# Pass 1 of the two-layer graph kernel: the hi/lo split pipeline goes from whole chunks to half-chunk steps over the four-slot ring, with its semaphore counts restated

A Trainium2 kernel in raw Bass, reviewed for correctness before it was run.

## The reference

~~~python
import numpy as np
import jax
import jax.numpy as jnp
def _softmax(x, axis=-1):
    return jax.nn.softmax(x, axis=axis)
def _gelu(x):
    return jax.nn.gelu(x, approximate=True)
def _silu(x):
    return jax.nn.silu(x)
def _sigmoid(x):
    return jax.nn.sigmoid(x)
def _layernorm(x, axis=-1, eps=1e-05):
    m = jnp.mean(x, axis=axis, keepdims=True)
    v = jnp.var(x, axis=axis, keepdims=True)
    return (x - m) / jnp.sqrt(v + eps)
def _scatter_add(tgt, idx, src, axis=0):
    return tgt.at[idx].add(src)
def _segment_sum(src, seg, n):
    return jax.ops.segment_sum(src, seg, n)
kernel_name = 'mk_adj_resnorm_d2_adj_r2_18570c'
def setup_inputs(seed: int=0):
    np.random.seed(seed)
    _w = jnp.asarray
    def _rec_inputs():
        import jax
        import jax.numpy as jnp
        _gk = jax.random.key(seed)
        x = -0.0005207 + 1.001 * jax.random.normal(jax.random.fold_in(_gk, 1), (4096, 128), jnp.float32)
        _a = jax.random.bernoulli(jax.random.fold_in(_gk, 2), 0.00390625, (4096, 4096))
        _a = jnp.logical_or(_a, jnp.swapaxes(_a, -1, -2))
        _a = jnp.logical_or(_a, jnp.eye(4096, dtype=bool))
        _af = _a.astype(jnp.float32)
        _af = _af * jax.random.uniform(jax.random.fold_in(_gk, 3), (4096, 4096), jnp.float32, 0.05, 5.41998)
        adj = _af
        return (x, adj)
    x, adj = _rec_inputs()
    def _L0_gnn_setup():
        import jax, jax.numpy as jnp
        import numpy as np
        N = 4096
        C = 128
        key = jax.random.key(seed)
        k1, k2, k3 = jax.random.split(key, 3)
        x = jax.random.normal(k1, (N, C), dtype=jnp.float32)
        evals = jax.random.uniform(k2, (N,), dtype=jnp.float32)
        evecs = jax.random.normal(k3, (N, N), dtype=jnp.float32)
        t = jnp.ones((1,), dtype=jnp.float32)
        return {'x': x, 'evals': evals, 'evecs': evecs, 't': t}
    _L0_gnn_all = _L0_gnn_setup()
    _L0_gnn_in = {k: v for k, v in _L0_gnn_all.items() if k in ('evals', 't')}
    del _L0_gnn_all
    def _L1_gnn_setup():
        import jax, jax.numpy as jnp
        import numpy as np
        key = jax.random.key(seed)
        k1, k2, k3, k4 = jax.random.split(key, 4)
        N, H = (4096, 128)
        inputs = jax.random.normal(k1, (N, H), dtype=jnp.float32)
        adj = jax.random.uniform(k2, (N, N), dtype=jnp.float32)
        W = jax.random.normal(k3, (H, H), dtype=jnp.float32)
        b = jax.random.normal(k4, (H,), dtype=jnpp.float32) if False else jax.random.normal(k4, (H,), dtype=jnp.float32)
        return {'inputs': inputs, 'adj': adj, 'W': W, 'b': b}
    _L1_gnn_all = _L1_gnn_setup()
    _L1_gnn_in = {k: v for k, v in _L1_gnn_all.items() if k in ('W', 'b')}
    del _L1_gnn_all
    return {'x': x, 'adj': adj, 'L0_gnn_evals': _L0_gnn_in['evals'], 'L0_gnn_t': _L0_gnn_in['t'], 'L1_gnn_W': _L1_gnn_in['W'], 'L1_gnn_b': _L1_gnn_in['b']}
def reference(x, adj, L0_gnn_evals, L0_gnn_t, L1_gnn_W, L1_gnn_b):
    import jax
    import jax.numpy as jnp
    def _L0_gnn_ref(x, evals, evecs, t):
        import jax, jax.numpy as jnp
        import numpy as np
        N = 4096
        C = 128
        t_eff = jnp.clip(t[0], 1e-08, None)
        x_spec = jnp.einsum('nk,nc->kc', evecs, x)
        coefs = jnp.exp(-evals * t_eff)[:, None]
        out = jnp.einsum('nk,kc->nc', evecs, coefs * x_spec)
        return out
    def _L1_gnn_ref(inputs, adj, W, b):
        import jax, jax.numpy as jnp
        import numpy as np
        N = adj.shape[0]
        adj_hat = adj + jnp.eye(N, dtype=adj.dtype)
        deg = jnp.sum(adj_hat, axis=1, keepdims=True)
        adj_norm = adj_hat / deg
        pre_sup = inputs @ W
        out = adj_norm @ pre_sup + b
        return jnp.tanh(out)
    x = _layernorm(x + _L0_gnn_ref(x, L0_gnn_evals, adj, L0_gnn_t), axis=-1)
    x = _layernorm(x + _L1_gnn_ref(x, adj, L1_gnn_W, L1_gnn_b), axis=-1)
    return x
_drawn_inputs = setup_inputs
def setup_inputs(seed=0):
    import zlib
    import numpy as np
    out = dict(_drawn_inputs(seed))
    spreads = {}
    factors = {}
    for name, (base, spread) in spreads.items():
        noise = np.random.default_rng([zlib.crc32(name.encode()), seed]).standard_normal(out[name].shape)
        drawn = base * np.exp(spread * noise) if base else spread * noise
        out[name] = jnp.asarray(drawn.astype(out[name].dtype))
    for name, factor in factors.items():
        out[name] = (out[name] * factor).astype(out[name].dtype)
    return out
~~~

## The kernel before

This version passed the check below.

~~~python
import concourse.bass as bass
from concourse import mybir
from contextlib import ExitStack
def spectral_then_graph_conv(nc, x, adj, evals, t, W, b, out):
    f32 = mybir.dt.float32
    f32r = mybir.dt.float32r
    ALU = mybir.AluOpType
    ACT = mybir.ActivationFunctionType
    P = 128
    N, C = x.shape
    assert C == P and N % (4 * P) == 0
    R = 4
    CW = 512
    NG = N // (R * P)
    NK = N // CW
    JB = CW // P
    PAIRS = 2 * NK
    RING = 4
    LAG = 2
    LAST = NG - 1
    EPS = 1e-5
    assert NG == NK and NG % 2 == 0
    ORDER = {2: list(range(NK)), 3: [*range(1, NK), 0]}
    AT_ACC, AT_TURN, AT_SUM = 2, 4, 5
    AT_X1T, AT_X1T_OUT, AT_P, AT_P_OUT = 10, 11, 12, 13
    AT_TANH, AT_STATS3, AT_STORE = 8, 10, 15
    adj_v = adj.rearrange("(g r p) (k w) -> g k p r w", r=R, p=P, w=CW)
    x_v = x.rearrange("(j p) c -> p j c", p=P)
    out_v = out.rearrange("(g r p) c -> g p r c", r=R, p=P)
    ctx = ExitStack()
    with ctx:
        def sb(name, shape, dt=f32):
            return ctx.enter_context(nc.sbuf_tensor(name, shape, dt))
        def sem(name):
            return ctx.enter_context(nc.semaphore(name))
        raw = sb("raw", [P, NK, R, CW])
        hi = sb("hi", [P, RING, 2 * CW], f32r)
        lo = sb("lo", [P, RING, 2 * CW], f32r)
        x_sb = sb("x_sb", [P, NG, R * C])
        xg_hi = sb("xg_hi", [P, 2, R * C], f32r)
        xg_lo = sb("xg_lo", [P, 2, R * C], f32r)
        s_hi = sb("s_hi", [P, N // P * C], f32r)
        s_lo = sb("s_lo", [P, N // P * C], f32r)
        p_hi = sb("p_hi", [P, NG, R * C], f32r)
        p_lo = sb("p_lo", [P, NG, R * C], f32r)
        stage = sb("stage", [P, 2, CW])
        x1_g = sb("x1_g", [P, R * C])
        h_g = sb("h_g", [P, R * C])
        th_g = sb("th_g", [P, R * C])
        y_g = sb("y_g", [P, R * C])
        o_g = sb("o_g", [P, R * C])
        ident = sb("ident", [P, P])
        w_sb = sb("w_sb", [P, C])
        b_bc = sb("b_bc", [P, C])
        ev = sb("ev", [N // P, P])
        t_bc = sb("t_bc", [N // P, 1])
        neg_t = sb("neg_t", [N // P, 1])
        ex = sb("ex", [N // P, P])
        coef = sb("coef", [P, N // P])
        rsum = sb("rsum", [P, NG, R * NK])
        deg = sb("deg", [P, R])
        deg1 = sb("deg1", [P, R])
        rdeg = sb("rdeg", [P, R])
        stats = sb("stats", [P, R, 6])
        msum, mdif, m2, mean, between, var = (sb(n, [P, R]) for n in ("msum", "mdif", "m2", "mean", "between", "var"))
        cen_g = sb("cen_g", [P, R * C])
        eps_sb = sb("eps_sb", [P, R])
        veps = sb("veps", [P, R])
        rstd = sb("rstd", [P, R])
        mhalf = sb("mhalf", [P, R])
        ps = ctx.enter_context(nc.psum_tensor("ps", [P, 8, CW], f32))
        acc = ps[:, 4:6, :]
        bank_a = ps[:, 6, :]
        bank_b = ps[:, 7, :]
        raw_in = [sem(f"raw_in{k}") for k in range(NK)]
        x_in, x_rest_in, w_in, b_in, ev_in, t_in = map(sem, ("x_in", "x_rest_in", "w_in", "b_in", "ev_in", "t_in"))
        stored = sem("stored")
        ident0, ident_ready = sem("ident0"), sem("ident_ready")
        mhalf_ready, eps_ready = sem("mhalf_ready"), sem("eps_ready")
        negt_ready, exp_ready, coefT_done, coef_ready = map(sem, ("negt_ready", "exp_ready", "coefT_done", "coef_ready"))
        xhi_ready, x_ready = sem("xhi_ready"), sem("x_ready")
        hi1_ready, lo1_ready, mm1_done = sem("hi1_ready"), sem("lo1_ready"), sem("mm1_done")
        spec_out, sT_done, shi_ready, s_ready = map(sem, ("spec_out", "sT_done", "shi_ready", "s_ready"))
        turned, hi_ready, lo_ready, mm_done = map(sem, ("turned", "hi_ready", "lo_ready", "mm_done"))
        acc_out, accT_done = sem("acc_out"), sem("accT_done")
        sum2, st2, halves2, betw2, mv2, ve2, cen2, rs2, x1_ready, x1_kept = map(
            sem, ("sum2", "st2", "halves2", "betw2", "mv2", "ve2", "cen2", "rs2", "x1_ready", "x1_kept"))
        x1T_done, x1T_ready, xw_done, phi_ready, p_ready = map(sem, ("x1T_done", "x1T_ready", "xw_done", "phi_ready", "p_ready"))
        sum3, sum3b, deg_s, deg1_s, rdeg_s, pre3, tanh_ready, y_ready = map(
            sem, ("sum3", "sum3b", "deg_s", "deg1_s", "rdeg_s", "pre3", "tanh_ready", "y_ready"))
        st3, halves3, betw3, mv3, ve3, cen3, rs3, out_ready = map(
            sem, ("st3", "halves3", "betw3", "mv3", "ve3", "cen3", "rs3", "out_ready"))
        block = ctx.enter_context(nc.Block())
        def group(which, e):
            return LAST - e if which == 2 else e - NG
        def loads(which, e):
            return e + NG if which == 2 else e + NG - 1
        def run_visits(eng, visit):
            visit(2, 0, None)
            with eng.Fori(1, NG) as e:
                visit(2, e, 2)
            visit(3, NG, 2)
            with eng.Fori(NG + 1, 2 * NG) as e:
                visit(3, e, 3)
        @block.sync
        def _(sp):
            def load(g, k, freed=None, count=None):
                if freed is not None:
                    sp.compute_val(adj_v[g, k].offset * 4)
                    sp.wait_ge(freed, count)
                sp.dma_start(raw[:, k], adj_v[g, k]).then_inc(raw_in[k], 16)
            sp.dma_start(x_sb[:, 0, :].rearrange("p (j c) -> p j c", c=C), x_v[:, 0:R, :]).then_inc(x_in, 16)
            load(0, 0)
            load(0, 1)
            sp.dma_start(x_sb[:, 1:NG, :].rearrange("p g (j c) -> p (g j) c", c=C),
                         x_v[:, R:N // P, :]).then_inc(x_rest_in, 16)
            for k in range(2, NK):
                load(0, k)
            with sp.Fori(1, NG) as v:
                for k in range(NK):
                    load(v, k, lo1_ready, (v - 1) * NK + (k + 1))
            with sp.Fori(1, NG) as e:
                for k in range(NK):
                    load(group(2, e), k, turned, (e - 1) * PAIRS + (2 * k + 2))
            with sp.Fori(NG + 1, 2 * NG) as e:
                for n, k in enumerate(ORDER[3]):
                    load(group(3, e), k, turned, (e - 1) * PAIRS + (2 * n + 2))
        @block.gpsimd
        def _(pool):
            nc.gpsimd.memset(ident[:, :], 0.0).then_inc(ident0, 1)
            pool.wait_ge(ident0, 1)
            nc.gpsimd.affine_select(out=ident[:, :], in_=ident[:, :], compare_op=ALU.not_equal, fill=1.0,
                                    base=0, pattern=[[-1, P]], channel_multiplier=1).then_inc(ident_ready, 1)
            nc.gpsimd.memset(mhalf[:, :], -0.5).then_inc(mhalf_ready, 1)
            pool.wait_ge(mhalf_ready, 1)
            nc.gpsimd.memset(eps_sb[:, :], EPS).then_inc(eps_ready, 1)
            pool.wait_ge(eps_ready, 1)
            def by_row(a):
                return a.unsqueeze(2).to_broadcast([P, R, C])
            def blocks(a):
                return a.rearrange("p (r c) -> p r c", c=C)
            def normalise(src, n, mv_sem, ve_sem, rs_sem, cen_sem):
                pool.wait_ge(mv_sem, n + 1)
                nc.gpsimd.tensor_tensor(veps[:, :], var[:, :], eps_sb[:, :], ALU.add).then_inc(ve_sem, 1)
                nc.gpsimd.tensor_tensor(blocks(cen_g[:, :]), blocks(src[:, :]), by_row(mean[:, :]),
                                        ALU.subtract).then_inc(cen_sem, 1)
                pool.wait_ge(ve_sem, n + 1)
                nc.gpsimd.tensor_tensor(rstd[:, :], veps[:, :], mhalf[:, :], ALU.pow).then_inc(rs_sem, 1)
                pool.wait_ge(cen_sem, n + 1)
                pool.wait_ge(rs_sem, n + 1)
            def scaled(dst):
                return nc.gpsimd.tensor_tensor(blocks(dst), blocks(cen_g[:, :]), by_row(rstd[:, :]), ALU.mult)
            def end2(n, g):
                if not isinstance(g, int):
                    pool.compute_val(x_sb[:, g, :].offset)
                normalise(h_g, n, mv2, ve2, rs2, cen2)
                scaled(x_sb[:, g, :]).then_inc(x1_kept, 1)
                scaled(x1_g[:, :]).then_inc(x1_ready, 1)
            def end3(n, g):
                pool.wait_ge(x1_kept, NG)
                pool.wait_ge(tanh_ready, n + 1)
                nc.gpsimd.tensor_tensor(y_g[:, :], x_sb[:, g, :], th_g[:, :], ALU.add).then_inc(y_ready, 1)
                normalise(y_g, n, mv3, ve3, rs3, cen3)
                if not (isinstance(n, int) and n == 0):
                    pool.wait_ge(stored, 16 * n)
                scaled(o_g[:, :]).then_inc(out_ready, 1)
            with pool.Fori(0, NG) as n:
                end2(n, LAST - n)
            end3(0, 0)
            with pool.Fori(1, NG) as n:
                end3(n, n)
        @block.scalar
        def _(act):
            act.dma_start(ev[:, :], evals.rearrange("(j p) -> j p", p=P)).then_inc(ev_in, 16)
            act.dma_start(t_bc[:, :], t.rearrange("(a n) -> a n", a=1).to_broadcast([N // P, 1])).then_inc(t_in, 16)
            act.dma_start(w_sb[:, :], W).then_inc(w_in, 16)
            act.dma_start(b_bc[:, :], b.rearrange("(a n) -> a n", a=1).to_broadcast([P, C])).then_inc(b_in, 16)
            act.wait_ge(ev_in, 16)
            act.wait_ge(negt_ready, 1)
            nc.scalar.activation(ex[:, :], ev[:, :], ACT.Exp, scale=neg_t[:, 0:1]).then_inc(exp_ready, 1)
            def split_x(v, par):
                if isinstance(v, int) and v == 0:
                    act.wait_ge(x_in, 16)
                else:
                    act.wait_ge(x_rest_in, 16)
                nc.scalar.activation(xg_hi[:, par, :], x_sb[:, v, :], ACT.Copy).then_inc(xhi_ready, 1)
            def chunk1(v, k):
                s = k % 2
                act.wait_ge(raw_in[k], 16 * v + 16)
                if not (isinstance(v, int) and v == 0 and k < 2):
                    act.wait_ge(mm1_done, NK * v + (k - 1))
                for r in range(R):
                    last = nc.scalar.activation(hi[:, 2 * s + r // 2, (r % 2) * CW:(r % 2 + 1) * CW],
                                                raw[:, k, r, :], ACT.Copy,
                                                accum_out=rsum[:, v, r * NK + k:r * NK + k + 1])
                last.then_inc(hi1_ready, 1)
            def visit1(v, par):
                for k in range(NK):
                    chunk1(v, k)
                    if k == NK // 2:
                        split_x(v + 1, 1 - par)
            split_x(0, 0)
            visit1(0, 0)
            with act.Fori(0, (NG - 2) // 2) as d:
                visit1(2 * d + 1, 1)
                visit1(2 * d + 2, 0)
            for i in range(NK + 4):
                if i < NK:
                    chunk1(LAST, i)
                if 0 <= (k := i - 2) < NK:
                    act.wait_ge(mm1_done, NK * LAST + k + 1)
                    if k >= 2:
                        act.wait_ge(sT_done, k - 1)
                    nc.scalar.activation(stage[:, k % 2, :], ps[:, k, :], ACT.Copy).then_inc(spec_out, 1)
                if 0 <= (k := i - 4) < NK:
                    act.wait_ge(sT_done, k + 1)
                    if k == 0:
                        act.wait_ge(coef_ready, 1)
                    for jj in range(JB):
                        j = k * JB + jj
                        last = nc.scalar.activation(s_hi[:, j * C:(j + 1) * C], ps[:, k, jj * C:(jj + 1) * C],
                                                    ACT.Copy, scale=coef[:, j:j + 1])
                    last.then_inc(shi_ready, 1)
            def acc_to_stage(e):
                act.wait_ge(mm_done, (e + 1) * PAIRS)
                nc.scalar.activation(stage[:, 0, :], acc[:, e % 2, :], ACT.Copy).then_inc(acc_out, 1)
            def ending(which, e, q):
                if q == AT_ACC:
                    acc_to_stage(e)
                if which == 2:
                    n, g = e, group(2, e)
                    if q == AT_X1T_OUT:
                        act.wait_ge(x1T_done, n + 1)
                        nc.scalar.activation(stage[:, 1, :], bank_b, ACT.Copy).then_inc(x1T_ready, 1)
                    if q == AT_P_OUT:
                        act.wait_ge(xw_done, n + 1)
                        nc.scalar.activation(p_hi[:, g, :], bank_a, ACT.Copy).then_inc(phi_ready, 1)
                if which == 3:
                    n, g = e - NG, group(3, e)
                    if q == AT_TANH:
                        act.wait_ge(pre3, n + 1)
                        nc.scalar.activation(th_g[:, :], h_g[:, :], ACT.Tanh).then_inc(tanh_ready, 1)
                    if q == AT_STORE:
                        act.wait_ge(out_ready, n + 1)
                        act.dma_start(out_v[g], o_g[:, :].rearrange("p (r c) -> p r c", c=C)).then_inc(stored, 16)
            def visit(which, e, before):
                for q in range(PAIRS):
                    act.wait_ge(turned, e * PAIRS + q + 1)
                    if before or q >= RING:
                        act.wait_ge(mm_done, e * PAIRS + (q - RING + 1))
                    nc.scalar.activation(hi[:, q % RING, :], ps[:, 2 * (q % 2):2 * (q % 2) + 2, :], ACT.Copy)\
                        .then_inc(hi_ready, 1)
                    if before:
                        ending(before, e - 1, q)
            run_visits(act, visit)
            for q in range(PAIRS):
                ending(3, 2 * NG - 1, q)
            act.wait_ge(stored, 16 * NG)
        @block.vector
        def _(dve):
            dve.wait_ge(t_in, 16)
            nc.vector.tensor_scalar(neg_t[:, :], t_bc[:, :], 1e-8, -1.0, ALU.max, ALU.mult).then_inc(negt_ready, 1)
            def split_x(v, par):
                dve.wait_ge(xhi_ready, v + 1)
                nc.vector.tensor_tensor(xg_lo[:, par, :], x_sb[:, v, :], xg_hi[:, par, :].bitcast(f32),
                                        ALU.subtract).then_inc(x_ready, 1)
            def chunk1(v, k):
                s = k % 2
                dve.wait_ge(hi1_ready, NK * v + k + 1)
                nc.vector.tensor_tensor(lo[:, 2 * s:2 * s + 2, :].rearrange("p a n -> p (a n)"),
                                        raw[:, k, :, :].rearrange("p r n -> p (r n)"),
                                        hi[:, 2 * s:2 * s + 2, :].rearrange("p a n -> p (a n)").bitcast(f32),
                                        ALU.subtract).then_inc(lo1_ready, 1)
            def visit1(v, par):
                for k in range(NK):
                    chunk1(v, k)
                    if k == NK // 2:
                        split_x(v + 1, 1 - par)
            split_x(0, 0)
            chunk1(0, 0)
            dve.wait_ge(coefT_done, 1)
            nc.vector.tensor_copy(coef[:, :], ps[:, NK - 1, 0:N // P]).then_inc(coef_ready, 1)
            for k in range(1, NK):
                chunk1(0, k)
            split_x(1, 1)
            with dve.Fori(0, (NG - 2) // 2) as d:
                visit1(2 * d + 1, 1)
                visit1(2 * d + 2, 0)
            for i in range(NK + 4):
                if i < NK:
                    chunk1(LAST, i)
                if 0 <= (k := i - 4) < NK:
                    dve.wait_ge(shi_ready, k + 1)
                    for jj in range(JB):
                        j = k * JB + jj
                        last = nc.vector.scalar_tensor_tensor(
                            out=s_lo[:, j * C:(j + 1) * C], in0=ps[:, k, jj * C:(jj + 1) * C],
                            scalar=coef[:, j:j + 1], in1=s_hi[:, j * C:(j + 1) * C].bitcast(f32),
                            op0=ALU.mult, op1=ALU.subtract)
                    last.then_inc(s_ready, 1)
            g_before = [None]
            def layer_stats(src, ready, n, st, halves, betw, done):
                dve.wait_ge(ready, n + 1)
                for r in range(R):
                    last = nc.vector.bn_stats(stats[:, r, :], src[:, r * C:(r + 1) * C])
                last.then_inc(st, 1)
                dve.wait_ge(st, n + 1)
                even, odd = stats[:, :, 0:3], stats[:, :, 3:6]
                nc.vector.tensor_tensor(msum[:, :], even[:, :, 1], odd[:, :, 1], ALU.add)
                nc.vector.tensor_tensor(mdif[:, :], even[:, :, 1], odd[:, :, 1], ALU.subtract)
                nc.vector.tensor_tensor(m2[:, :], even[:, :, 2], odd[:, :, 2], ALU.add).then_inc(halves, 1)
                dve.wait_ge(halves, n + 1)
                nc.vector.tensor_scalar(mean[:, :], msum[:, :], 0.5, None, ALU.mult)
                nc.vector.scalar_tensor_tensor(out=between[:, :], in0=mdif[:, :], scalar=0.25, in1=mdif[:, :],
                                               op0=ALU.mult, op1=ALU.mult).then_inc(betw, 1)
                dve.wait_ge(betw, n + 1)
                nc.vector.scalar_tensor_tensor(out=var[:, :], in0=m2[:, :], scalar=1.0 / C, in1=between[:, :],
                                               op0=ALU.mult, op1=ALU.add).then_inc(done, 1)
            def ending(which, e, q):
                if which == 2:
                    n, g = e, g_before[0]
                    if q == AT_SUM:
                        dve.wait_ge(accT_done, e + 1)
                        nc.vector.tensor_tensor(h_g[:, :], bank_a, x_sb[:, g, :], ALU.add).then_inc(sum2, 1)
                        layer_stats(h_g, sum2, n, st2, halves2, betw2, mv2)
                    if q == AT_P_OUT:
                        dve.wait_ge(phi_ready, n + 1)
                        nc.vector.tensor_tensor(p_lo[:, g, :], bank_a, p_hi[:, g, :].bitcast(f32),
                                                ALU.subtract).then_inc(p_ready, 1)
                if which == 3:
                    n, g = e - NG, g_before[0]
                    if q == AT_SUM:
                        dve.wait_ge(accT_done, e + 1)
                        nc.vector.tensor_tensor(h_g[:, :], bank_a, p_hi[:, g, :].bitcast(f32), ALU.add)\
                            .then_inc(sum3, 1)
                        nc.vector.tensor_reduce(deg[:, :], rsum[:, g, :].rearrange("p (r k) -> p r k", k=NK),
                                                mybir.AxisListType.X, ALU.add).then_inc(deg_s, 1)
                        dve.wait_ge(sum3, n + 1)
                        nc.vector.tensor_tensor(h_g[:, :], h_g[:, :], p_lo[:, g, :].bitcast(f32), ALU.add)\
                            .then_inc(sum3b, 1)
                        dve.wait_ge(deg_s, n + 1)
                        nc.vector.tensor_scalar_add(deg1[:, :], deg[:, :], 1.0).then_inc(deg1_s, 1)
                        dve.wait_ge(deg1_s, n + 1)
                        nc.vector.reciprocal(rdeg[:, :], deg1[:, :]).then_inc(rdeg_s, 1)
                        dve.wait_ge(sum3b, n + 1)
                        dve.wait_ge(rdeg_s, n + 1)
                        for r in range(R):
                            last = nc.vector.scalar_tensor_tensor(
                                out=h_g[:, r * C:(r + 1) * C], in0=h_g[:, r * C:(r + 1) * C],
                                scalar=rdeg[:, r:r + 1], in1=b_bc[:, :], op0=ALU.mult, op1=ALU.add)
                        last.then_inc(pre3, 1)
                    if q == AT_STATS3:
                        layer_stats(y_g, y_ready, n, st3, halves3, betw3, mv3)
            def visit(which, e, before):
                if before:
                    g_before[0] = group(before, e - 1)
                    if not isinstance(e, int):
                        dve.compute_val(x_sb[:, g_before[0], :].offset)
                for q in range(PAIRS):
                    dve.wait_ge(hi_ready, e * PAIRS + q + 1)
                    nc.vector.tensor_tensor(lo[:, q % RING, :],
                                            ps[:, 2 * (q % 2):2 * (q % 2) + 2, :].rearrange("p a n -> p (a n)"),
                                            hi[:, q % RING, :].bitcast(f32), ALU.subtract).then_inc(lo_ready, 1)
                    if before:
                        ending(before, e - 1, q)
            dve.wait_ge(x_rest_in, 16)
            dve.wait_ge(b_in, 16)
            run_visits(dve, visit)
            g_before[0] = LAST
            for q in range(PAIRS):
                ending(3, 2 * NG - 1, q)
        @block.tensor
        def _(pe):
            pe.wait_ge(ident_ready, 1)
            pe.wait_ge(exp_ready, 1)
            nc.tensor.transpose(ps[:, NK - 1, 0:N // P], ex[:, :], ident[0:N // P, 0:N // P]).then_inc(coefT_done, 1)
            def chunk1(v, k, par, first, final):
                pe.wait_ge(lo1_ready, NK * v + k + 1)
                s = k % 2
                for r in range(R):
                    xh, xl = (a[:, par, r * C:(r + 1) * C] for a in (xg_hi, xg_lo))
                    ah, al = (a[:, 2 * s + r // 2, (r % 2) * CW:(r % 2 + 1) * CW] for a in (hi, lo))
                    nc.tensor.matmul(ps[:, k, :], xh, ah, start=first and r == 0, stop=False)
                    nc.tensor.matmul(ps[:, k, :], xh, al, start=False, stop=False)
                    last = nc.tensor.matmul(ps[:, k, :], xl, ah, start=False, stop=final and r == R - 1)
                last.then_inc(mm1_done, 1)
            def visit1(v, par, first=False):
                pe.wait_ge(x_ready, v + 1)
                for k in range(NK):
                    if first and k == NK - 1:
                        pe.wait_ge(coef_ready, 1)
                    chunk1(v, k, par, first, False)
            visit1(0, 0, first=True)
            with pe.Fori(0, (NG - 2) // 2) as d:
                visit1(2 * d + 1, 1)
                visit1(2 * d + 2, 0)
            pe.wait_ge(x_ready, NG)
            for i in range(NK + 2):
                if i < NK:
                    chunk1(LAST, i, 1, False, True)
                if 0 <= (k := i - 2) < NK:
                    pe.wait_ge(spec_out, k + 1)
                    for jj in range(JB):
                        last = nc.tensor.transpose(ps[:, k, jj * C:(jj + 1) * C],
                                                   stage[:, k % 2, jj * P:(jj + 1) * P], ident[:, :])
                    last.then_inc(sT_done, 1)
            def turn(which, e, q):
                k = ORDER[which][q // 2]
                if q % 2 == 0:
                    pe.wait_ge(raw_in[k], loads(which, e) * 16)
                for jj in range(2):
                    cols = (2 * (q % 2) + jj) * P
                    for r in range(R):
                        last = nc.tensor.transpose(ps[:, 2 * (q % 2) + jj, r * P:(r + 1) * P],
                                                   raw[:, k, r, cols:cols + P], ident[:, :])
                last.then_inc(turned, 1)
            def products(which, e, q):
                k = ORDER[which][q // 2]
                v_hi, v_lo = (s_hi, s_lo) if which == 2 else \
                    (a[:, :, :].rearrange("p g n -> p (g n)") for a in (p_hi, p_lo))
                out_t = acc[:, e % 2, :]
                for jj in range(2):
                    j = k * JB + 2 * (q % 2) + jj
                    vh, vl = (a[:, j * C:(j + 1) * C] for a in (v_hi, v_lo))
                    ah, al = (a[:, q % RING, jj * CW:(jj + 1) * CW] for a in (hi, lo))
                    nc.tensor.matmul(out_t, vh, ah, start=q == 0 and jj == 0, stop=False)
                    nc.tensor.matmul(out_t, vh, al, start=False, stop=False)
                    last = nc.tensor.matmul(out_t, vl, ah, start=False, stop=q == PAIRS - 1 and jj == 1)
                last.then_inc(mm_done, 1)
            def ending(which, e, q):
                if q == AT_TURN:
                    pe.wait_ge(acc_out, e + 1)
                    for r in range(R):
                        last = nc.tensor.transpose(bank_a[:, r * C:(r + 1) * C], stage[:, 0, r * P:(r + 1) * P],
                                                   ident[:, :])
                    last.then_inc(accT_done, 1)
                if which == 2 and q == AT_X1T:
                    pe.wait_ge(x1_ready, e + 1)
                    for r in range(R):
                        last = nc.tensor.transpose(bank_b[:, r * P:(r + 1) * P], x1_g[:, r * C:(r + 1) * C],
                                                   ident[:, :])
                    last.then_inc(x1T_done, 1)
                if which == 2 and q == AT_P:
                    pe.wait_ge(x1T_ready, e + 1)
                    pe.wait_ge(sum2, e + 1)
                    for r in range(R):
                        last = nc.tensor.matmul(bank_a[:, r * C:(r + 1) * C], stage[:, 1, r * P:(r + 1) * P],
                                                w_sb[:, :], start=True, stop=True)
                    last.then_inc(xw_done, 1)
            def visit(which, e, before):
                for q in range(PAIRS):
                    if before or q >= LAG:
                        pe.wait_ge(lo_ready, e * PAIRS + (q - LAG + 1))
                    elif q < LAG:
                        pe.wait_ge(s_ready, 2 * q + 2)
                    turn(which, e, q)
                    if q >= LAG:
                        k = ORDER[which][(q - LAG) // 2]
                        if q == LAG:
                            if not before:
                                pe.wait_ge(s_ready, 5)
                            if which == 3 and before == 2:
                                pe.wait_ge(p_ready, NG - 1)
                        if not before and (q - LAG) % 2 == 0:
                            pe.wait_ge(s_ready, k + 1)
                        products(which, e, q - LAG)
                    elif before:
                        if which == 3 and q == 0 and before == 3:
                            pe.wait_ge(p_ready, NG)
                        products(before, e - 1, PAIRS + q - LAG)
                    if before:
                        ending(before, e - 1, q)
            pe.wait_ge(w_in, 16)
            run_visits(pe, visit)
            for q in range(PAIRS):
                if q < LAG:
                    pe.wait_ge(lo_ready, 2 * NG * PAIRS + (q - LAG + 1))
                    products(3, 2 * NG - 1, PAIRS + q - LAG)
                ending(3, 2 * NG - 1, q)
_INS = ['x', 'adj', 'L0_gnn_evals', 'L0_gnn_t', 'L1_gnn_W', 'L1_gnn_b']
def kernel(**inputs):
    import numpy as _np
    import concourse.bacc as _bacc
    from concourse import mybir as _mybir
    from concourse.bass_utils import run_bass_kernel_spmd as _run
    nc = _bacc.Bacc("TRN2", target_bir_lowering=False, num_devices=1)
    arrays, args = {}, []
    for name in _INS:
        a = _np.ascontiguousarray(inputs[name])
        arrays[f"in_{name}_dram"] = a
        args.append(nc.dram_tensor(f"in_{name}_dram", a.shape, _mybir.dt.from_np(a.dtype), kind="ExternalInput").ap())
    shape = arrays["in_x_dram"].shape
    args.append(nc.dram_tensor("out_0_dram", shape, _mybir.dt.float32, kind="ExternalOutput").ap())
    spectral_then_graph_conv(nc, *args)
    r = _run(nc, [arrays], core_ids=[0])
    return r.results[0]["out_0_dram"]
~~~

## The change

Pass 1 streams `adj` in [128, 4, 512] chunks, splits each into float32r `hi` and `lo` parts on ScalarE and VectorE, and accumulates `xᵀ·adj` into eight PSUM banks. The change hands the ring over one slot at a time: each chunk becomes two halves of two row blocks, and `hi1_ready`, `lo1_ready` and `mm1_done` advance once per half. VectorE can start after two activations and TensorE after half a chunk, so the three engines overlap more tightly. Pass 1 then uses the same `q % RING` scheme and `PAIRS`-per-visit counting as the later passes.

~~~diff
--- before.py
+++ after.py
@@ -117,9 +117,9 @@
             for k in range(2, NK):
                 load(0, k)
             with sp.Fori(1, NG) as v:
                 for k in range(NK):
-                    load(v, k, lo1_ready, (v - 1) * NK + (k + 1))
+                    load(v, k, lo1_ready, (v - 1) * PAIRS + (2 * k + 2))
             with sp.Fori(1, NG) as e:
                 for k in range(NK):
                     load(group(2, e), k, turned, (e - 1) * PAIRS + (2 * k + 2))
             with sp.Fori(NG + 1, 2 * NG) as e:
@@ -184,17 +184,18 @@
                 else:
                     act.wait_ge(x_rest_in, 16)
                 nc.scalar.activation(xg_hi[:, par, :], x_sb[:, v, :], ACT.Copy).then_inc(xhi_ready, 1)
             def chunk1(v, k):
-                s = k % 2
                 act.wait_ge(raw_in[k], 16 * v + 16)
-                if not (isinstance(v, int) and v == 0 and k < 2):
-                    act.wait_ge(mm1_done, NK * v + (k - 1))
-                for r in range(R):
-                    last = nc.scalar.activation(hi[:, 2 * s + r // 2, (r % 2) * CW:(r % 2 + 1) * CW],
-                                                raw[:, k, r, :], ACT.Copy,
-                                                accum_out=rsum[:, v, r * NK + k:r * NK + k + 1])
-                last.then_inc(hi1_ready, 1)
+                for h in range(2):
+                    q = 2 * k + h
+                    if not (isinstance(v, int) and v == 0 and q < RING):
+                        act.wait_ge(mm1_done, PAIRS * v + (q - RING + 1))
+                    for r in (2 * h, 2 * h + 1):
+                        last = nc.scalar.activation(hi[:, q % RING, (r % 2) * CW:(r % 2 + 1) * CW],
+                                                    raw[:, k, r, :], ACT.Copy,
+                                                    accum_out=rsum[:, v, r * NK + k:r * NK + k + 1])
+                    last.then_inc(hi1_ready, 1)
             def visit1(v, par):
                 for k in range(NK):
                     chunk1(v, k)
                     if k == NK // 2:
@@ -207,9 +208,9 @@
             for i in range(NK + 4):
                 if i < NK:
                     chunk1(LAST, i)
                 if 0 <= (k := i - 2) < NK:
-                    act.wait_ge(mm1_done, NK * LAST + k + 1)
+                    act.wait_ge(mm1_done, PAIRS * LAST + 2 * k + 2)
                     if k >= 2:
                         act.wait_ge(sT_done, k - 1)
                     nc.scalar.activation(stage[:, k % 2, :], ps[:, k, :], ACT.Copy).then_inc(spec_out, 1)
                 if 0 <= (k := i - 4) < NK:
@@ -264,14 +265,14 @@
                 dve.wait_ge(xhi_ready, v + 1)
                 nc.vector.tensor_tensor(xg_lo[:, par, :], x_sb[:, v, :], xg_hi[:, par, :].bitcast(f32),
                                         ALU.subtract).then_inc(x_ready, 1)
             def chunk1(v, k):
-                s = k % 2
-                dve.wait_ge(hi1_ready, NK * v + k + 1)
-                nc.vector.tensor_tensor(lo[:, 2 * s:2 * s + 2, :].rearrange("p a n -> p (a n)"),
-                                        raw[:, k, :, :].rearrange("p r n -> p (r n)"),
-                                        hi[:, 2 * s:2 * s + 2, :].rearrange("p a n -> p (a n)").bitcast(f32),
-                                        ALU.subtract).then_inc(lo1_ready, 1)
+                for h in range(2):
+                    q = 2 * k + h
+                    dve.wait_ge(hi1_ready, PAIRS * v + (q + 1))
+                    nc.vector.tensor_tensor(lo[:, q % RING, :],
+                                            raw[:, k, 2 * h:2 * h + 2, :].rearrange("p r n -> p (r n)"),
+                                            hi[:, q % RING, :].bitcast(f32), ALU.subtract).then_inc(lo1_ready, 1)
             def visit1(v, par):
                 for k in range(NK):
                     chunk1(v, k)
                     if k == NK // 2:
@@ -374,17 +375,18 @@
             pe.wait_ge(ident_ready, 1)
             pe.wait_ge(exp_ready, 1)
             nc.tensor.transpose(ps[:, NK - 1, 0:N // P], ex[:, :], ident[0:N // P, 0:N // P]).then_inc(coefT_done, 1)
             def chunk1(v, k, par, first, final):
-                pe.wait_ge(lo1_ready, NK * v + k + 1)
-                s = k % 2
-                for r in range(R):
-                    xh, xl = (a[:, par, r * C:(r + 1) * C] for a in (xg_hi, xg_lo))
-                    ah, al = (a[:, 2 * s + r // 2, (r % 2) * CW:(r % 2 + 1) * CW] for a in (hi, lo))
-                    nc.tensor.matmul(ps[:, k, :], xh, ah, start=first and r == 0, stop=False)
-                    nc.tensor.matmul(ps[:, k, :], xh, al, start=False, stop=False)
-                    last = nc.tensor.matmul(ps[:, k, :], xl, ah, start=False, stop=final and r == R - 1)
-                last.then_inc(mm1_done, 1)
+                for h in range(2):
+                    q = 2 * k + h
+                    pe.wait_ge(lo1_ready, PAIRS * v + (q + 1))
+                    for r in (2 * h, 2 * h + 1):
+                        xh, xl = (a[:, par, r * C:(r + 1) * C] for a in (xg_hi, xg_lo))
+                        ah, al = (a[:, q % RING, (r % 2) * CW:(r % 2 + 1) * CW] for a in (hi, lo))
+                        nc.tensor.matmul(ps[:, k, :], xh, ah, start=first and r == 0, stop=False)
+                        nc.tensor.matmul(ps[:, k, :], xh, al, start=False, stop=False)
+                        last = nc.tensor.matmul(ps[:, k, :], xl, ah, start=False, stop=final and r == R - 1)
+                    last.then_inc(mm1_done, 1)
             def visit1(v, par, first=False):
                 pe.wait_ge(x_ready, v + 1)
                 for k in range(NK):
                     if first and k == NK - 1:
~~~

## The check

The check is the build for the chip, then a run in the instruction-level simulator with its race detector on. The run must end, and the outputs must be finite and agree with the reference within bounds. The ways it can end:

A. it passes
B. a data race: two accesses to the same memory (SBUF, PSUM or DRAM) that nothing orders, a PSUM bank conflict among them
C. a semaphore race: a wait that different increments can meet, or an increment or clear that is not ordered with a wait and can change what the wait sees
D. deadlock or hang: instructions wait on each other for ever, whether the build finds the cycle, the simulator stops, or the run times out
E. NaN or inf turns up in an output or on the way
F. wrong values: finite, but they differ from the reference by more than the check allows
G. a read of memory that was never written or still holds another tile's data, or an access out of bounds
H. the build refuses the kernel: no space, an operand or instruction that the hardware rules do not allow, or a check of the builder such as low-precision accumulation
I. the chip stops the program with an error

## The review, before the run

Constants: N=4096, NG=NK=8, PAIRS=16, RING=4, LAST=7. Let G = 16v + q be the global half index, with q = 2k + h. Since 16 % 4 = 0, slot `q % RING` equals G % 4 in every visit.

**Ring reuse of `hi` (highest risk).** The previous user of the slot is half G−4, which is finished when `mm1_done` ≥ G−3. The code waits for `PAIRS * v + (q - RING + 1)` = G−3, which is exact.
- At v=1, q=0 it waits for 13, so half 12 is done. That half used slot 0.
- At v=0, q=4 it waits for 1.
- The skip covers only v=0, q<4, the first use of each slot. LAST is an int but not 0, so its waits stay.

**Ring reuse of `lo`.** VectorE writes a slot after `hi1_ready` ≥ G+1. ScalarE raised that only after its own wait on half G−4's matmuls. TensorE waits `lo1_ready` ≥ G+1, which also covers its read of `hi`.

**Counts.** Each of the three semaphores has one producer and rises by 2 per chunk, 16 per visit, 128 in all. Every consumer was restated:
- The SP load uses `(v - 1) * PAIRS + (2 * k + 2)`, both halves of chunk k in visit v−1.
- The ScalarE tail uses `PAIRS * LAST + 2 * k + 2`. At k=7 this is 128, the full total.
- No `NK * v` wait on these three semaphores remains.

**`raw` refill.** Both `lo1_ready` increments of a chunk imply that VectorE read both halves. VectorE waited on both `hi1_ready` increments, so ScalarE's reads are finished too. Pass 2 refills wait on `turned`, which TensorE raises after consuming all 128 `lo1_ready` counts.

**Pass 1 to pass 2.** Visit (2, 0) writes `hi` slots 0–3 with no `mm_done` wait. This is safe because ScalarE's tail has already waited for `mm1_done` = 128. VectorE's first `lo` writes follow through `hi_ready`.

**`xg_hi` / `xg_lo` parity.** `split_x(v + 1, 1 - par)` runs after chunk 4 of visit v. The last wait before it is 16v + 6, so visit v−1, the last reader of that parity, is complete. VectorE's `xg_lo` write follows `xhi_ready`.

**PSUM.** `start=first and r == 0` fires only in h=0, and `stop=final and r == R - 1` only in h=1. Each bank keeps one unbroken group in the same r order with the same three products, so sums do not change. By the Trainium skill's page on PSUM, a second start would drop the partial sum; none is issued. Bank 7's early use for `coef` is still guarded by `coef_ready` before k=7. ScalarE reads bank k only after both halves are done, and TensorE transposes back only after `spec_out`.

**Deadlock.** In the tail, ScalarE's second half of chunk i needs `mm1_done` 16·7 + 2i − 2, meaning chunk i−2 is complete. That matches the old chunk-level dependence. TensorE waits for `spec_out` of chunk i−2 after its chunk i, and ScalarE issues that copy after splitting chunk i, without needing chunk i+1. VectorE's `shi_ready` waits keep their distance of four. At the start, `coefT_done` comes before any TensorE wait on pass 1 data.

**Shapes.** `raw[:, k, 2 * h:2 * h + 2, :]` flattens to 1024 contiguous elements and matches `hi[:, q % RING, :]`. Row block r lands at `(r % 2) * CW` for both writer and reader, so r=2,3 land in slot 2k+1, as before. `rsum` columns `r * NK + k` are each written once per visit.

**Builder.** The `v`-based register counts with negative constants have the same form as `e * PAIRS + (q - RING + 1)`, which already built. Extra waits per loop body are modest.

Least trust: ScalarE's `mm1_done` wait, where one count too few would let `hi` be overwritten under a matmul. The numbers above close it.

Chances: A 94, B 2, C 1, D 1, E 0.3, F 0.7, G 0.3, H 0.5, I 0.2.

Forecast: A.

## The result

The version passed the check.

## Which parts matter

Each of these was run through the same check:

- the change without its part at lines 188 to 196 (from `s = k % 2`) of the kernel before: failed with a data race ("RaceCondition: Single-core race (core 0) / WRITE(hi) without proper synchronization with prior op READ(hi) which is PE instruction #10, but this WRITE is only synchronized with PE instructions through #7. / Prior Instruction I-2077 :  PE Matmult out=[dt.float32@ps_set:[[4096, 128], [1, 512]]] in=[dt.float32r@hi_set+1024:[[4096, 128], [1, 512]], dt.float32r@xg_lo_set+256:[[1024, 128], [1, 128]]] start_tensor_calc=False stop_tensor_calc=False tile_size=(128, 128) tile_position=(0, 0) ")
- the change without its part at lines 268 to 273 (from `s = k % 2`) of the kernel before: read memory that it had not written, or went out of bounds ("RuntimeError: Attempt to read data for sbuf tensor raw (id: 6) accessed memory that's uninitialized")
- the change without its part at lines 378 to 386 (from `pe.wait_ge(lo1_ready, NK * v + k + 1)`) of the kernel before: failed with a data race ("RaceCondition: Single-core race (core 0) / READ(hi) without proper synchronization with prior op WRITE(hi) which is Activation instruction #9, but this READ is only synchronized with Activation instructions through #8. / Prior Instruction I-386 : ACT Activation out=[dt.float32r@hi_set+1024:[[4096, 128], [1, 512]], dt.float32@rsum_set+16:[[256, 128], [1, 1]]] in=[dt.float32@raw_set+1024:[[16384, 128], [1, 512]], 0, 1, 0] func=ActivationFunctionType.Copy ")

## Why

The change passes because every wait on `hi1_ready`, `lo1_ready` and `mm1_done` was restated together with its increment. Each semaphore now rises twice per chunk, 16 per visit and 128 over the eight visits. A mixture of old and new counts is the small slip that can break it, and three runs show three such mixtures.

**ScalarE's reuse of `hi`.** Let G = 16v + q. Because 16 is a multiple of `RING`, `q % RING` equals G % 4 in every visit. `act.wait_ge(mm1_done, PAIRS * v + (q - RING + 1))` asks for G − 3, so half G − 4, the slot's last user, is finished.

With the old ScalarE block, chunk (0, 2) waits for `mm1_done` ≥ 1 and then writes slots 0 and 1. That run failed with a race.
- The coefficient transpose is TensorE instruction 1, and the six matmuls of half 0 are 2 to 7, which matches "only synchronized with PE instructions through #7".
- Instruction 10 is the third product of r = 2 in half 1. It reads `hi_set+1024`, which is slot 1, and `xg_lo_set+256`.

So one count covered only half of what ScalarE overwrote.

**TensorE's read of `hi`.** `pe.wait_ge(lo1_ready, PAIRS * v + (q + 1))` covers exactly the half about to be multiplied. VectorE's own `hi1_ready` wait carries ScalarE's writes along.

With the old TensorE block, a wait for 1 admits all four row blocks after half 0. The race report names Activation #9. Counting four DMA starts, Exp, `split_x`, r = 0 and r = 1 gives 8, so #9 is r = 2 of chunk (0, 0). Its operands agree: `hi_set+1024`, `raw_set+1024` and `rsum_set+16`, the last being 2·8 + 0.

**VectorE's read of `raw`.** VectorE has no wait on `raw_in`. It relies on `hi1_ready`, which ScalarE raises after its own `raw_in[k]` wait. `dve.wait_ge(hi1_ready, PAIRS * v + (q + 1))` keeps that link.

With the old VectorE block, chunk (0, 1) waits for 2, which chunk 0's second half already supplies. Nothing then shows that `raw[:, 1]` has landed. That run read uninitialised `raw`. The message does not name the trip. By the same count, the old block's chunk (0, 0) also reads `hi` slot 1 after only half 0. The tool reported `raw`, and the output does not say why that came first.

**Counts with no left-out run.** The following is by reading only.
- The SP refill waits for `(v - 1) * PAIRS + (2 * k + 2)`. The old count at v = 1, k = 0 would be 1, which lets the DMA overwrite `raw[:, 0]` before its second half is split (not run).
- The ScalarE tail waits for `PAIRS * LAST + 2 * k + 2`. The old count at k = 0 would be 57, reached midway through visit 3, so that wait would prove nothing about the last visit. The copy of bank 0 would still be ordered by ScalarE's own ring wait in chunk (7, 2), which asks for 114 (not run).

**Numerics.** `start=first and r == 0` fires only in h = 0, and the r order and the three products are unchanged. Each bank therefore keeps the same accumulation sequence.

The evidence does not settle whether the finer hand-over saves time, since no timing is shown.

## On a chip

The pass orders the accesses in the simulator, but the change doubles the completion increments of `hi1_ready`, `lo1_ready` and `mm1_done`, on ScalarE, VectorE and TensorE, from 64 to 128 each. The Trainium skill's VectorE page on perf modes names a trn2 bug in which high-rate increments from one engine can deadlock another, and advises spacing dense ones. Whether this kernel's rate comes near that is shown by nothing here.

## The review in hindsight

The forecast was right. The deciding step was to number the halves globally, G = 16v + q, and check each threshold against the half that last used the slot: "The code waits for `PAIRS * v + (q - RING + 1)` = G−3, which is exact." The review also checked that no `NK * v` wait on the three semaphores remained. That is the property which the three left-out runs break one block at a time.

It named ScalarE's `mm1_done` wait as the place deserving the least trust, and the run with the old ScalarE block raced there, on slot 1 of `hi`.

One dependence stayed implicit. Under "`raw` refill" the review covers overwriting `raw`, but it never says that VectorE's first read of a chunk rests on ScalarE's `raw_in[k]` wait passed on through `hi1_ready`. The run with the old VectorE block failed by reading unwritten `raw`. The verdict did not suffer, because the new count keeps that link.

## What to carry to other kernels

When a semaphore's step becomes finer, list its increment and every wait on it across all engines, and restate them as one set; here each mixture that was run failed. Check a ring wait by numbering uses globally and asking which use the threshold proves finished, since a count that once meant a whole chunk may now cover only half of it. Also follow waits that stand in for others: VectorE knew that `raw` had landed only through ScalarE's `hi1_ready`, and an old count there turned into a read of unwritten memory.
